# A change to a kernel

A Trainium2 kernel in raw Bass. Each change is traced through the code before it is run; then its result is given, and at the end why.

## The inputs

From the reference program:

~~~python
kernel_name = 'mk_macaron_d1_jaxref_r4_7f045b'
~~~

The reference program's inputs, by name, type and shape:

~~~text
L0_attn_hidden: float32 [8, 1024, 256]
L0_attn_Wk: float32 [64, 256]
L0_attn_Wv: float32 [64, 256]
L0_attn_Wq: float32 [64, 256]
L0_attn_Wo: float32 [256, 64]
L0_attn_ckw: float32 [64, 4]
L0_attn_ckb: float32 [64]
L0_attn_cvw: float32 [64, 4]
L0_attn_cvb: float32 [64]
L0_attn_cqw: float32 [64, 4]
L0_attn_cqb: float32 [64]
L0_attn_mW1: float32 [64, 64]
L0_attn_mW2: float32 [64, 64]
L0_attn_aW: float32 [64, 256]
L0_attn_ab: float32 [64]
L0_attn_eW: float32 [64, 256]
L0_attn_eb: float32 [64]
L0_attn_tW: float32 [64, 256]
L0_attn_tb: float32 [64]
L0_attn_norm_g: float32 [256]
L0_attn_gW: float32 [256, 256]
L0_attn_gb: float32 [256]
L0_ffn_gate_w: float32 [256, 8]
L0_ffn_w1: float32 [8, 256, 1024]
L0_ffn_w2: float32 [8, 1024, 256]
~~~

## The kernel

This version passes the check below. Parts that the changes do not touch are left out, as marked.

~~~python
from contextlib import ExitStack
import concourse.bass as bass
from concourse import mybir
F32 = mybir.dt.float32
BF16 = mybir.dt.bfloat16
I32 = mybir.dt.int32
ALU = mybir.AluOpType
ACT = mybir.ActivationFunctionType
AX = mybir.AxisListType
P = 128
B, S, H = 8, 1024, 256
D = 64
CH = 128
NCH = S // CH
TOK = B * S
NT = TOK // P
KH = H // P
E, F, CAP = 8, 1024, 320
# ... lines 19 to 24 left out
EPS = 1e-6
BIG = 16384.0
TAPS = 4
BW = B * CH
# ... lines 29 to 36 left out
def route(nc, sems, ctx, ps, t, name):
    def sem(n):
        return sems[n]
    def sb(n, shape, dt):
        return ctx.enter_context(nc.sbuf_tensor(f"{name}_{n}", shape, dt))
    logits, ones_row = t["logits"], t["ones_row"]
# ... lines 43 to 151 left out
def experts(nc, sems, ctx, ps, t, name, rows_dram, result_dram):
    def sem(n):
        return sems[n]
    def sb(n, shape, dt=F32):
        return ctx.enter_context(nc.sbuf_tensor(f"{name}_{n}", shape, dt))
# ... lines 157 to 161 left out
    spare = sb("spare", [P, 1])
# ... lines 163 to 197 left out
    with nc.Block() as block:
# ... lines 199 to 245 left out
        def _(dve):
            v = nc.vector
            def norm(g):
                dve.wait_ge(gathered, 16 * PT * (g + 1))
                for i in range(PT):
                    v.bn_stats(stats[:, i, :], rows[:, bass.ds(g * PT + i, 1), :].rearrange("p o h -> p (o h)")
                               ).then_inc(stats_done, 1)
                dve.wait_ge(stats_done, PT * (g + 1))
                v.memset(spare[:], 0.0)
                for i in range(PT):
                    v.bn_aggr(moments[:, i, :], stats[:, i, :]).then_inc(moments_done, 1)
                dve.wait_ge(moments_done, PT * (g + 1))
                v.tensor_scalar(var_eps[:], moments[:, :, 1], LN_EPS, None, ALU.add).then_inc(var_done, 1)
                dve.wait_ge(rstd_done, g + 1)
                for i in range(PT):
                    v.tensor_scalar(normed[:, i, :], rows[:, bass.ds(g * PT + i, 1), :].rearrange("p o h -> p (o h)"),
                                    moments[:, i, 0:1], rstd[:, i:i + 1], ALU.subtract,
                                    ALU.mult).then_inc(normed_ready, 1)
# ... lines 264 to 316 left out
        def _(pe):
            def logits(g, i):
                pe.wait_ge(turned_copied, PT * g + i + 1)
                for k in range(KH):
                    last = nc.tensor.matmul(ps[:, 5, i * E:(i + 1) * E], normedT[:, k, i * P:(i + 1) * P],
                                            t["gate_w"][:, k, :], start=(k == 0), stop=(k == KH - 1))
                return last
# ... lines 324 to 361 left out
def first_logits(nc, sems, ctx, ps, t, x_dram, xT_dram, x1_dram):
    def sem(n):
        return sems[n]
# ... lines 365 to 369 left out
    consts = sem("consts")
# ... lines 371 to 381 left out
    with nc.Block() as block:
# ... lines 383 to 401 left out
        def _(dve):
# ... lines 403 to 411 left out
            v.tensor_tensor(t["gate_c"][:], t["gate_w"][:], bc(mean[:].unsqueeze(1), [P, KH, E]),
                            ALU.subtract).then_inc(centred, 1)
            with dve.Fori(0, TOK // GROUP // 2) as n:
                for i in range(2):
                    dve.wait_ge(made, n * 2 + i + 1)
                    v.tensor_copy(t["logits"][:, bass.ds(n * (2 * PER) + i * PER, PER), :],
                                  ps[:, i, 0:PER * E].rearrange("p (n e) -> p n e", e=E)).then_inc(read, 1)
        @block.tensor
        def _(pe):
            pe.wait_ge(consts, 16 * len(loads))
# ... lines 422 to 440 left out
def memory_attention(nc, sems, ctx, ps, t, x_dram, out_dram, d):
    def sem(n):
        return sems[n]
    def sb(n, shape, dt=F32):
        return ctx.enter_context(nc.sbuf_tensor(f"att_{n}", shape, dt))
    def two(n, shape):
        return [sb(f"{n}{i}", shape) for i in range(2)]
    HALF = B // 2
    HW = HALF * CH
    w_kv, w_qq, w_ae = sb("w_kv", [P, KH, P]), sb("w_qq", [P, KH, P]), sb("w_ae", [P, KH, P])
    w_gt = sb("w_gt", [P, KH, H + D])
    w_o = sb("w_o", [D, H])
    conv_kv, conv_q = sb("conv_kv", [P, TAPS + 1]), sb("conv_q", [P, TAPS + 1])
    b_ae, b_t, b_g, norm_g = sb("b_ae", [P, 1]), sb("b_t", [P, D]), sb("b_g", [P, H]), sb("norm_g", [P, H])
    mean_a, mean_e = sb("mean_a", [P, P]), sb("mean_e", [P, P])
    fold, fold_low = sb("fold", [P, D]), sb("fold_low", [P, D])
    x_norm = sb("x_norm", [P, B, H])
# ... lines 458 to 493 stand in the diff
    x_turned, x_turned_copied = sem("x_turned"), sem("x_turned_copied")
    kv_made, kv_copied, q_made, q_copied = sem("kv_made"), sem("kv_copied"), sem("q_made"), sem("q_copied")
    kv_conv, q_conv, halo_kv, halo_q = sem("kv_conv"), sem("q_conv"), sem("halo_kv"), sem("halo_q")
    ae_made, ae_sig, rates_made, keep_ready, eta_ready = (sem(n) for n in ("ae_made", "ae_sig", "rates_made", "keep_ready", "eta_ready"))
    mom_ready, carry_ready, m_ready, ab_ready, ends_ready = (sem(n) for n in ("mom_ready", "carry_ready", "m_ready", "ab_ready", "ends_ready"))
    qab_ready, mix_ready = sem("qab_ready"), sem("mix_ready")
    gate_made, gate_read = sem("gate_made"), sem("gate_read")
    t_abs, t_exp, t_ln, t_soft, t_sum, theta_ready = (sem(n) for n in ("t_abs", "t_exp", "t_ln", "t_soft", "t_sum", "theta_ready"))
    k_turned, k_squared, km_ready, knorm_ready = (sem(n) for n in ("k_turned", "k_squared", "km_ready", "knorm_ready"))
    qk_made, p1_ready = sem("qk_made"), sem("p1_ready")
    pre_made, sig_ready, hid_ready, tmp_ready, slope_ready = (sem(n) for n in ("pre_made", "sig_ready", "hid_ready", "tmp_ready", "slope_ready"))
    hid_turned, hid_turned_copied, hid_m_ready = sem("hid_turned"), sem("hid_turned_copied"), sem("hid_m_ready")
    res_made, dpre_ready, squared, nsum_ready, small = (sem(n) for n in ("res_made", "dpre_ready", "squared", "nsum_ready", "small"))
    grad_w1_ready, grad_w2_ready = sem("grad_w1_ready"), sem("grad_w2_ready")
    pre2_made, sig2_ready, hid2_ready, hid2_ab_ready = (sem(n) for n in ("pre2_made", "sig2_ready", "hid2_ready", "hid2_ab_ready"))
    hh_made, p2_ready, ret_made, ret_copied = (sem(n) for n in ("hh_made", "p2_ready", "ret_made", "ret_copied"))
    state_made, state_copied, state_turned, w2_copied, gram_made, gram_copied = (
        sem(n) for n in ("state_made", "state_copied", "state_turned", "w2_copied", "gram_made", "gram_copied"))
    o_made, o_squared, o_meaned, o_rs_ready, gated_ready = (sem(n) for n in ("o_made", "o_squared", "o_meaned", "o_rs_ready", "gated_ready"))
    res_loaded, x2_ready, x2_stored, x2_turned, x2_turned_copied = (
        sem(n) for n in ("res_loaded", "x2_ready", "x2_stored", "x2_turned", "x2_turned_copied"))
    lg_made, lg_read = sem("lg_made"), sem("lg_read")
    x_v = x_dram.rearrange("(b c t) h -> c t b h", b=B, t=CH)
    out_v = out_dram.rearrange("(b c t) h -> c t b h", b=B, t=CH)
    def kmajor(a):
        return a.rearrange("(k p) n -> p k n", p=P)
    def step_of(a, c):
        return a[bass.ds(c, 1), :, :, :].rearrange("o t b h -> t (o b) h")
    loads = [(w_kv[:], kmajor(d["w_kv"])), (w_qq[:], kmajor(d["w_qq"])), (w_ae[:], kmajor(d["w_ae"])),
# ... lines 523 to 529 stand in the diff
        return pair.rearrange("p a (b n) -> p (a b) n", n=CH)
    with nc.Block() as block:
        @block.sync
        def _(sp):
            def load_x(c):
                sp.dma_start(x_norm[:], step_of(x_v, c)).then_inc(x_loaded, 16)
            def load_res(c):
                sp.dma_start(x_res[:], step_of(x_v, c)).then_inc(res_loaded, 16)
            def store(c):
                sp.wait_ge(x2_ready, 2 * c + 2)
                sp.dma_start(step_of(out_v, c), x_res[:]).then_inc(x2_stored, 16)
            load_x(0)
            for dst, src in loads:
                sp.dma_start(dst, src).then_inc(consts, 16)
# ... lines 544 to 546 left out
            with sp.Fori(0, NCH - 2) as c:
# ... lines 548 to 551 left out
                sp.wait_ge(x2_turned, 2 * c + 2)
                load_res(c + 1)
            store(NCH - 2)
            sp.wait_ge(x2_stored, 16 * (NCH - 1))
            sp.wait_ge(x2_turned, 2 * (NCH - 1))
            load_res(NCH - 1)
            store(NCH - 1)
            sp.wait_ge(x2_stored, 16 * NCH)
        @block.gpsimd
        def _(pool):
            g = nc.gpsimd
            def prep(c, par, first):
                pool.wait_ge(ab_ready, c + 1)
# ... lines 565 to 571 stand in the diff
                                bc(carry[:, :, CH - 1:CH], [P, B, D]), ALU.mult).then_inc(mix_ready, 1)
            def hidden(c, par, first):
                pool.wait_ge(hid_ready, c + 1)
                if not first:
                    pool.wait_ge(state_made, c)
                g.tensor_tensor(hid_m[:], bc(hid[:].unsqueeze(2), [P, B, 2, D]),
                                bc(ENDS[par][:].unsqueeze(3), [P, B, 2, D]), ALU.mult).then_inc(hid_m_ready, 1)
            def norm(c):
                pool.wait_ge(var_done, c + 1)
                g.tensor_tensor(rstd[:], var_eps[:], t["minus_half"][:, 0:B], ALU.pow).then_inc(rstd_done, 1)
# ... lines 582 to 584 left out
            def residual(c, par):
                pool.wait_ge(res_loaded, 16 * c + 16)
                for h in range(2):
                    n = slice(h * HALF, (h + 1) * HALF)
                    pool.wait_ge(o_meaned, 2 * c + h + 1)
                    g.tensor_tensor(o_rs[:, n], o_mean[:, n], t["minus_half"][:, n], ALU.pow).then_inc(o_rs_ready, 1)
                    pool.wait_ge(gated_ready, 2 * c + h + 1)
                    g.tensor_tensor(x_res[:, n, :], x_res[:, n, :], GATE[par][:, n, :], ALU.add).then_inc(x2_ready, 1)
            def step(c, par, first, last, norm_too=True):
                pool.wait_ge(ends_ready, c + 1)
# ... lines 595 to 603 left out
            norm(1)
            step(0, 0, True, False)
            with pool.Fori(0, NCH // 2 - 2) as i:
                step(i * 2 + 1, 1, False, False)
                step(i * 2 + 2, 0, False, False)
            step(NCH - 3, 1, False, False)
            step(NCH - 2, 0, False, False, norm_too=False)
            step(NCH - 1, 1, False, True, norm_too=False)
        @block.vector
        def _(dve):
            v = nc.vector
# ... lines 615 to 629 stand in the diff
                dve.wait_ge(stats_done, B * c + B)
                v.memset(spare[:], 0.0)
                for b in range(B):
# ... lines 633 to 649 stand in the diff
                for n, j in enumerate(range(TAPS - 2, -1, -1)):
                    for y, x, w, done in lanes:
                        dve.wait_ge(done, TAPS * c + n + 1)
                        v.scalar_tensor_tensor(y[:], x[:, :, j:j + CH], w[:, j:j + 1], y[:], ALU.mult,
                                               ALU.add).then_inc(done, 1)
                dve.wait_ge(kv_conv, TAPS * c + TAPS)
                v.tensor_copy(raw_kv[:, :, 0:TAPS - 1], raw_kv[:, :, CH:CH + TAPS - 1]).then_inc(halo_kv, 1)
                dve.wait_ge(q_conv, TAPS * c + TAPS)
                v.tensor_copy(raw_q[:, :, 0:TAPS - 1], raw_q[:, :, CH:CH + TAPS - 1]).then_inc(halo_q, 1)
            def momentum_scans(c, first):
                dve.wait_ge(eta_ready, c + 1)
                for b in range(B):
                    v.tensor_tensor_scan(mom[:, b, :], eta[:, b, :], t["ident"][:], 0.0, ALU.mult,
                                         ALU.add).then_inc(mom_ready, 1)
                if not first:
                    dve.wait_ge(mix_ready, 2 * c)
                for b in range(B):
                    v.tensor_tensor_scan(carry[D:P, b, :], eta[D:P, b, :], zeros[D:P, :], 1.0, ALU.mult,
                                         ALU.add).then_inc(carry_ready, 1)
            def memory_scans(c, par, first):
                dve.wait_ge(keep_ready, c + 1)
                dve.wait_ge(mom_ready, B * c + B)
                for b in range(B):
                    v.tensor_tensor_scan(M[par][:, b, :], keep[:, b, :], mom[:, b, :], 0.0, ALU.mult,
                                         ALU.add).then_inc(m_ready, 1)
# ... lines 675 to 683 left out
                v.tensor_copy(ENDS[par][:, :, 1:2], mom[:, :, CH - 1:CH]).then_inc(ends_ready, 1)
            def gates(c, par, pairs, first):
                if not first:
                    dve.wait_ge(x2_ready, 2 * c - 2)
                for i in pairs:
                    dve.wait_ge(gate_made, 4 * c + i + 1)
                    src = A if i % 2 else BB
                    v.tensor_tensor(GATE[par][:, 2 * i:2 * i + 2, :], src[:, :, 0:H],
                                    bc(b_g[:].unsqueeze(1), [P, 2, H]), ALU.add)
                    v.tensor_tensor(theta_pre[:, 2 * i:2 * i + 2, :], src[:, :, H:H + D],
                                    bc(b_t[:].unsqueeze(1), [P, 2, D]), ALU.add).then_inc(gate_read, 1)
# ... lines 695 to 702 left out
            def keys(c, par, first):
                dve.wait_ge(k_turned, c + 1)
                dve.wait_ge(ends_ready, c + 1)
# ... lines 706 to 708 left out
                v.tensor_reduce(KNORM[par][:], k_sq[:], AX.X, ALU.add).then_inc(knorm_ready, 1)
                dve.wait_ge(qk_made, c + 1)
                v.tensor_tensor(P1[par][:], wide(A), M[par][:], ALU.mult).then_inc(p1_ready, 1)
            def hidden(c, first):
# ... lines 713 to 716 left out
                v.tensor_tensor(hid[:], pre, sig_h[:], ALU.mult).then_inc(hid_ready, 1)
                dve.wait_ge(hid_ready, c + 1)
                v.scalar_tensor_tensor(slope[:], sig_h[:], 1.0, hid[:], ALU.subtract, ALU.mult).then_inc(tmp_ready, 1)
                dve.wait_ge(tmp_ready, c + 1)
                v.tensor_tensor(slope[:], sig_h[:], slope[:], ALU.subtract).then_inc(slope_ready, 1)
            def gradients(c, par):
                dve.wait_ge(res_made, c + 1)
                dve.wait_ge(slope_ready, c + 1)
                v.tensor_tensor(dpre[:], wide(C)[:, :, D:P], slope[:], ALU.mult).then_inc(dpre_ready, 1)
                dve.wait_ge(squared, 3 * c + 3)
                v.tensor_reduce(nsum[:], squares[:], AX.X, ALU.add).then_inc(nsum_ready, 1)
                dve.wait_ge(nsum_ready, c + 1)
                dve.wait_ge(knorm_ready, c + 1)
# ... lines 730 to 732 left out
                v.tensor_tensor(n3[:], n1[:], n2[:], ALU.add).then_inc(small, 1)
                dve.wait_ge(small, 4 * c + 3)
                v.tensor_scalar(n4[:], n3[:], 0.04, EPS * EPS, ALU.mult, ALU.max).then_inc(n_clipped, 1)
# ... lines 736 to 742 left out
                v.tensor_tensor(grad_w2[:], wide(C)[:, :, 0:D], bc(factor[:].unsqueeze(2), [P, B, D]),
                                ALU.mult).then_inc(grad_w2_ready, 1)
            def second_hidden(c, par):
                dve.wait_ge(sig2_ready, c + 1)
                v.tensor_tensor(hid2[:], wide(DD), sig_h2[:], ALU.mult).then_inc(hid2_ready, 1)
                dve.wait_ge(hid2_ready, c + 1)
                v.tensor_tensor(hid2_ab[:], hid2[:], AB[par][:], ALU.mult).then_inc(hid2_ab_ready, 1)
# ... lines 750 to 771 stand in the diff
                if not last:
                    convolve(c + 1, 1 - par, first)
                second_hidden(c, par)
                if not last:
                    momentum_scans(c + 1, False)
                second_scores(c, par)
                if not last:
                    memory_scans(c + 1, 1 - par, first)
                    gates(c + 1, 1 - par, range(4), first)
# ... lines 781 to 798 stand in the diff
                step(i * 2 + 2, 0, False, False)
# ... lines 800 to 805 stand in the diff
            def turned(c, first):
                if not first:
                    act.wait_ge(gate_made, 4 * c)
# ... lines 809 to 827 stand in the diff
                s.activation(keep[:], wide(BB), ACT.Copy, bias=1.0, scale=-0.1).then_inc(keep_ready, 1)
                act.wait_ge(rates_made, 2 * c + 2)
                s.activation(eta[:], wide(A), ACT.Copy, bias=0.05, scale=0.9).then_inc(eta_ready, 1)
            def thetas(c, first):
# ... lines 832 to 836 left out
                s.activation(theta_log[:], theta_log[:], ACT.Ln, bias=1.0).then_inc(t_ln, 1)
            def keys(c, first):
                act.wait_ge(km_ready, c + 1)
                if not first:
                    act.wait_ge(knorm_ready, c)
                s.activation(k_sq[:], wide(BB)[:, :, 0:D], ACT.Square).then_inc(k_squared, 1)
            def hidden(c, first):
                act.wait_ge(pre_made, c + 1)
                if not first:
                    act.wait_ge(slope_ready, c)
                s.activation(sig_h[:], C[:, 0, :].rearrange("p (b n) -> p b n", n=D),
# ... lines 848 to 854 stand in the diff
            def gradients(c):
                act.wait_ge(dpre_ready, c + 1)
                s.activation(squares[:, 1, :, :], wide(C)[:, :, 0:D], ACT.Square).then_inc(squared, 1)
                s.activation(squares[:, 2, :, :], dpre[:], ACT.Square).then_inc(squared, 1)
            def second_hidden(c):
                act.wait_ge(pre2_made, c + 1)
                s.activation(sig_h2[:], wide(DD), ACT.Sigmoid).then_inc(sig2_ready, 1)
# ... lines 862 to 919 stand in the diff
            step(0, 0, True, False)
            with act.Fori(0, NCH // 2 - 1) as i:
# ... lines 922 to 935 stand in the diff
                                                       x_norm[:, h * HALF + b, k * P:(k + 1) * P], t["ident"][:])
                    last.then_inc(x_turned, 1)
            def project(c, dst, w, done):
                for h in range(2):
                    for k in range(KH):
# ... lines 941 to 953 stand in the diff
                    for h in range(2):
                        last = mm(dst[:, h, :], w[:], sig_ae[:, h * HW:(h + 1) * HW], start=True, stop=True)
                    last.then_inc(rates_made, 1)
            def gates(c, pairs):
                for i in pairs:
                    dst = A if i % 2 else BB
                    if i == 0:
                        pe.wait_ge(keep_ready, c + 1)
                    elif i == 1:
# ... lines 963 to 965 left out
                    for j in range(2):
                        b = 2 * i + j
                        for k in range(KH):
                            last = mm(dst[:, j, 0:H + D], xT[:, k, b * CH:(b + 1) * CH], w_gt[:, k, :],
                                      start=(k == 0), stop=(k == KH - 1))
                    last.then_inc(gate_made, 1)
            def keys(c, par):
                pe.wait_ge(kv_conv, TAPS * c + TAPS)
                pe.wait_ge(gate_read, 4 * c + 3)
                for b in range(B):
                    last = nc.tensor.transpose(wide(BB)[:, b, :], KV[par][:, b, :], t["ident"][:])
                last.then_inc(k_turned, 1)
# ... lines 978 to 1000 stand in the diff
                pe.wait_ge(gram_copied, c + 1)
# ... lines 1002 to 1045 stand in the diff
                for b in range(B):
# ... lines 1047 to 1110 stand in the diff
            step(0, 0, True, False)
            with pe.Fori(0, NCH // 2 - 1) as i:
# ... lines 1113 to 1118 stand in the diff
            return whole.enter_context(nc.sbuf_tensor(n, shape, dt))
        ps = whole.enter_context(nc.psum_tensor("ps", [P, 8, 512], F32))
        t = {
            "ident": keep("ident", [P, P]), "iota": keep("iota", [P, P]), "partition": keep("partition", [P, 1]),
            "rank_of_expert": keep("rank_of_expert", [P, E]), "gate_w": keep("gate_w", [P, KH, E]),
            "gate_c": keep("gate_c", [P, KH, E]), "mean_w": keep("mean_w", [P, P]),
            "upper": keep("upper", [P, P], BF16), "ones_bf": keep("ones_bf", [P, P], BF16),
            "ones_row": keep("ones_row", [P, P]), "minus_half": keep("minus_half", [P, B]), "logits": keep("logits", [P, NT, E]),
# ... lines 1127 to 1129 left out
        for n in ("ident", "iota", "partition", "rank", "gate_w", "upper", "mean_w", "ones"):
            t["d_" + n] = d[n]
        x1 = nc.dram_tensor("x1", (TOK, H), F32, kind="Internal").ap()
        first = Semaphores(nc, sems, "first_")
# ... lines 1134 to 1194 left out
~~~

## The check

Each version is built for the chip and then run in the instruction-level simulator with its race detector on. The run must end, and the outputs must be finite and agree with the reference within bounds. A version can fail by a data race, a semaphore race, a deadlock, NaN or inf, wrong values, a read of memory that it has not written, or a refusal by the build. The simulator fills memory that was never written with NaN and refuses most reads of bytes that still belong to an earlier tile.

## Change 1, to the kernel above

~~~diff
--- before.py
+++ after.py
@@ -458,36 +458,37 @@
     stats, moments, var_eps, rstd = sb("stats", [P, B, 6]), sb("moments", [P, B, 2]), sb("var_eps", [P, B]), sb("rstd", [P, B])
     xT = sb("xT", [P, KH, BW])
     raw_kv, raw_q = sb("raw_kv", [P, B, TAPS - 1 + CH]), sb("raw_q", [P, B, TAPS - 1 + CH])
-    sig_ae = sb("sig_ae", [P, BW])
     keep, eta = sb("keep", [P, B, CH]), sb("eta", [P, B, CH])
     mom = sb("mom", [P, B, CH])
+    sig_ae = mom[:].rearrange("p b n -> p (b n)")
     carry = sb("carry", [P, B, CH])
     theta_pre, theta_log = sb("theta_pre", [P, B, D]), sb("theta_log", [P, B, D])
     theta_sum = sb("theta_sum", [P, B])
     k_sq = sb("k_sq", [P, B, D])
     zeros = sb("zeros", [P, CH])
     ab_start = sb("ab_start", [P, 1])
-    KV, Q, QAB = two("KV", [P, B, CH]), two("Q", [P, B, CH]), two("QAB", [P, B, CH])
+    Q = sb("Q", [P, B, CH])
+    KV, QAB = two("KV", [P, B, CH]), two("QAB", [P, B, CH])
     P1, M, AB = two("P1", [P, B, CH]), two("M", [P, B, CH]), two("AB", [P, B, CH])
     spare = sb("spare", [P, 1])
     KM, MIX = two("KM", [P, B, 2, D]), two("MIX", [P, B, P])
     GATE, ENDS = two("GATE", [P, B, H]), two("ENDS", [P, B, 2])
     THETA, KNORM = two("THETA", [P, B]), two("KNORM", [P, B])
     x_res = sb("x_res", [P, B, H])
-    state, read_w = sb("state", [P, B, 3 * D]), sb("read_w", [P, B, P])
+    state, read_w = two("state", [P, B, 3 * D]), sb("read_w", [P, B, P])
     sig_h, hid, slope = sb("sig_h", [P, B, D]), sb("hid", [P, B, D]), sb("slope", [P, B, D])
     hid_m = sb("hid_m", [P, B, 2, D])
     squares = sb("squares", [P, 3, B, D])
     dpre, grad_w1, grad_w2 = sb("dpre", [P, B, D]), sb("grad_w1", [P, B, 2, D]), sb("grad_w2", [P, B, D])
     nsum = sb("nsum", [P, 3, B])
     n1, n2, n3, n4, n5, factor = (sb(f"n{i}", [P, B]) for i in range(6))
-    hid2, hid2_ab, P2 = (sb(n, [P, B, CH]) for n in ("hid2", "hid2_ab", "P2"))
-    sig_h2 = hid2
+    hid2, hid2_ab = (sb(n, [P, B, CH]) for n in ("hid2", "hid2_ab"))
+    sig_h2 = P2 = hid2
     retrieved = sb("retrieved", [D, B, CH])
     o_sq = squares[:].rearrange("p a b n -> p (a b n)")[:, 0:HALF * H].rearrange("p (b n) -> p b n", n=H)
     o_sum, o_mean, o_rs = sb("o_sum", [P, B]), sb("o_mean", [P, B]), sb("o_rs", [P, B])
-    x2T = xT
-    consts, folded, started = sem("consts"), sem("folded"), sem("started")
+    x2T = sb("x2T", [P, KH, BW])
+    consts, folded = sem("consts"), sem("folded")
     x_loaded = sem("x_loaded")
     stats_done, moments_done, rstd_done, x_normed = sem("stats_done"), sem("moments_done"), sem("rstd_done"), sem("x_normed")
     var_done, n_clipped, powered = sem("var_done"), sem("n_clipped"), sem("powered")
@@ -523,7 +524,8 @@
              (w_gt[:], kmajor(d["w_gt"])), (w_o[:], d["w_o"]), (conv_kv[:], d["conv_kv"]), (conv_q[:], d["conv_q"]),
              (b_ae[:], d["b_ae"]), (b_t[:], d["b_t"]), (b_g[:], d["b_g"]), (norm_g[:], d["norm_g"]),
              (mean_a[:], d["mean_a"]), (mean_e[:], d["mean_e"]), (fold[:], d["fold"]), (fold_low[:], d["fold_low"]),
-             (state[0:D, :, 0:D], d["w1T"]), (state[0:D, :, D:2 * D], d["w1T"]), (state[0:D, :, 2 * D:3 * D], d["w2T"]),
+             (state[0][0:D, :, 0:D], d["w1T"]), (state[0][0:D, :, D:2 * D], d["w1T"]),
+             (state[0][0:D, :, 2 * D:3 * D], d["w2T"]),
              (read_w[0:D, :, 0:D], d["w2T"]), (read_w[D:P, :, 0:D], d["minus_i"]), (ab_start[:], d["ab_start"])]
     A, BB, C, DD = (ps[:, 2 * i:2 * i + 2, :] for i in range(4))
     def wide(pair):
@@ -565,7 +567,7 @@
                 pool.wait_ge(q_conv, TAPS * c + TAPS)
                 if not first:
                     pool.wait_ge(state_made, c - 1)
-                g.tensor_tensor(QAB[par][:], Q[par][:], AB[par][:], ALU.mult).then_inc(qab_ready, 1)
+                g.tensor_tensor(QAB[par][:], Q[:], AB[par][:], ALU.mult).then_inc(qab_ready, 1)
                 g.tensor_tensor(MIX[par][:, :, 0:D], bc(fold[:].unsqueeze(1), [P, B, D]),
                                 bc(AB[par][:, :, CH - 1:CH], [P, B, D]), ALU.mult).then_inc(mix_ready, 1)
                 g.tensor_tensor(MIX[par][:, :, D:P], bc(fold_low[:].unsqueeze(1), [P, B, D]),
@@ -615,15 +617,16 @@
             def start():
                 dve.wait_ge(consts, 16 * len(loads))
                 v.memset(zeros[:], 0.0).then_inc(folded, 1)
+                v.memset(spare[:], 0.0).then_inc(lg_read, 1)
                 v.memset(raw_kv[:, :, 0:TAPS - 1], 0.0).then_inc(halo_kv, 1)
                 v.memset(raw_q[:, :, 0:TAPS - 1], 0.0).then_inc(halo_q, 1)
                 v.memset(carry[0:D, :, :], 0.0).then_inc(folded, 1)
-                v.memset(state[D:P, :, :], 0.0).then_inc(folded, 1)
+                v.memset(state[0][D:P, :, :], 0.0).then_inc(folded, 1)
                 v.tensor_tensor(w_gt[:, :, 0:H], w_gt[:, :, 0:H], bc(norm_g[:].unsqueeze(1), [P, KH, H]),
                                 ALU.mult).then_inc(folded, 1)
                 v.tensor_tensor(b_g[:], b_g[:], norm_g[:], ALU.mult).then_inc(folded, 1)
                 dve.wait_ge(folded, 5)
-            def norm(c):
+            def moments_of(c):
                 dve.wait_ge(x_loaded, 16 * c + 16)
                 for b in range(B):
                     v.bn_stats(stats[:, b, :], x_norm[:, b, :]).then_inc(stats_done, 1)
@@ -633,17 +636,21 @@
                     v.bn_aggr(moments[:, b, :], stats[:, b, :]).then_inc(moments_done, 1)
                 dve.wait_ge(moments_done, B * c + B)
                 v.tensor_scalar(var_eps[:], moments[:, :, 1], LN_EPS, None, ALU.add).then_inc(var_done, 1)
+            def normalise(c):
                 dve.wait_ge(rstd_done, c + 1)
                 for b in range(B):
                     v.tensor_scalar(x_norm[:, b, :], x_norm[:, b, :], moments[:, b, 0:1], rstd[:, b:b + 1],
                                     ALU.subtract, ALU.mult).then_inc(x_normed, 1)
-            def convolve(c, par, first):
+            def convolve(c, par, first, very_first=False):
                 dve.wait_ge(kv_copied, c + 1)
                 dve.wait_ge(q_copied, c + 1)
                 if not first:
                     dve.wait_ge(state_made, c - 1)
+                    dve.wait_ge(hh_made, c - 1)
+                if not very_first:
                     dve.wait_ge(qab_ready, c)
-                lanes = [(KV[par], raw_kv, conv_kv, kv_conv), (Q[par], raw_q, conv_q, q_conv)]
+                    dve.wait_ge(qk_made, c)
+                lanes = [(KV[par], raw_kv, conv_kv, kv_conv), (Q, raw_q, conv_q, q_conv)]
                 for y, x, w, done in lanes:
                     v.tensor_scalar(y[:], x[:, :, TAPS - 1:TAPS - 1 + CH], w[:, TAPS - 1:TAPS], w[:, TAPS:TAPS + 1],
                                     ALU.mult, ALU.add).then_inc(done, 1)
@@ -750,22 +757,21 @@
             def second_scores(c, par):
                 dve.wait_ge(hh_made, c + 1)
                 v.tensor_tensor(P2[:], wide(C), M[par][:], ALU.mult).then_inc(p2_ready, 1)
-            def gated_output(c, par):
-                for h in range(2):
-                    n = slice(h * HALF, (h + 1) * HALF)
-                    dve.wait_ge(o_squared, B * c + HALF * (h + 1))
-                    v.tensor_scalar(o_mean[:, n], o_sum[:, n], 1.0 / H, EPS, ALU.mult, ALU.add).then_inc(o_meaned, 1)
-                    dve.wait_ge(o_rs_ready, 2 * c + h + 1)
-                    src = (C if h else DD).rearrange("p a (b n) -> p (a b) n", n=H)
-                    for b in range(HALF):
-                        bb = h * HALF + b
-                        last = v.scalar_tensor_tensor(GATE[par][:, bb, :], src[:, b, :], o_rs[:, bb:bb + 1],
-                                                      GATE[par][:, bb, :], ALU.mult, ALU.mult)
-                    last.then_inc(gated_ready, 1)
+            def gated_output(c, par, h):
+                n = slice(h * HALF, (h + 1) * HALF)
+                dve.wait_ge(o_squared, B * c + HALF * (h + 1))
+                v.tensor_scalar(o_mean[:, n], o_sum[:, n], 1.0 / H, EPS, ALU.mult, ALU.add).then_inc(o_meaned, 1)
+                dve.wait_ge(o_rs_ready, 2 * c + h + 1)
+                src = (BB if h else DD).rearrange("p a (b n) -> p (a b) n", n=H)
+                for b in range(HALF):
+                    bb = h * HALF + b
+                    last = v.scalar_tensor_tensor(GATE[par][:, bb, :], src[:, b, :], o_rs[:, bb:bb + 1],
+                                                  GATE[par][:, bb, :], ALU.mult, ALU.mult)
+                last.then_inc(gated_ready, 1)
             def logits(c):
                 dve.wait_ge(lg_made, c + 1)
                 v.tensor_copy(t["logits"][:].rearrange("p (b c) e -> p b c e", c=NCH)[:, :, bass.ds(c, 1), :],
-                              DD[:, 0, 0:B * E].rearrange("p (b o e) -> p b o e", o=1, e=E)).then_inc(lg_read, 1)
+                              C[:, 0, 0:B * E].rearrange("p (b o e) -> p b o e", o=1, e=E)).then_inc(lg_read, 1)
             def step(c, par, first, last, norm_too=True):
                 hidden(c, first)
                 gradients(c, par)
@@ -781,18 +787,24 @@
                     keys(c + 1, 1 - par, False)
                     thetas(c + 1, 1 - par)
                 if norm_too:
-                    norm(c + 2)
-                gated_output(c, par)
-                logits(c)
+                    moments_of(c + 2)
+                gated_output(c, par, 0)
+                if norm_too:
+                    normalise(c + 2)
+                gated_output(c, par, 1)
+                if not first:
+                    logits(c - 1)
             start()
-            norm(0)
-            convolve(0, 0, True)
+            moments_of(0)
+            normalise(0)
+            convolve(0, 0, True, True)
             momentum_scans(0, True)
             memory_scans(0, 0, True)
             gates(0, 0, range(4), True)
             keys(0, 0, True)
             thetas(0, 0)
-            norm(1)
+            moments_of(1)
+            normalise(1)
             step(0, 0, True, False)
             with dve.Fori(0, NCH // 2 - 2) as i:
                 step(i * 2 + 1, 1, False, False)
@@ -800,6 +812,7 @@
             step(NCH - 3, 1, False, False)
             step(NCH - 2, 0, False, False, norm_too=False)
             step(NCH - 1, 1, False, True, norm_too=False)
+            logits(NCH - 1)
         @block.scalar
         def _(act):
             s = nc.scalar
@@ -809,19 +822,21 @@
                 for h, src in enumerate((A, BB)):
                     act.wait_ge(x_turned, 2 * c + h + 1)
                     s.copy(xT[:, :, h * HW:(h + 1) * HW], src).then_inc(x_turned_copied, 1)
-            def projections(c):
+            def kv_projection(c):
                 act.wait_ge(halo_kv, c + 1)
                 act.wait_ge(kv_made, c + 1)
                 s.copy(raw_kv[:, :, TAPS - 1:], wide(A)).then_inc(kv_copied, 1)
+            def q_projection(c):
                 act.wait_ge(halo_q, c + 1)
                 act.wait_ge(q_made, c + 1)
                 s.copy(raw_q[:, :, TAPS - 1:], wide(BB)).then_inc(q_copied, 1)
+            def sigmoids(c, first):
+                act.wait_ge(ae_made, c + 1)
+                if not first:
+                    act.wait_ge(ends_ready, c)
+                s.activation(sig_ae, A.rearrange("p a n -> p (a n)"), ACT.Sigmoid,
+                             bias=b_ae[:, 0:1]).then_inc(ae_sig, 1)
             def rates(c, first):
-                act.wait_ge(ae_made, c + 1)
-                if not first:
-                    act.wait_ge(rates_made, 2 * c)
-                s.activation(sig_ae[:], A.rearrange("p a n -> p (a n)"), ACT.Sigmoid,
-                             bias=b_ae[:, 0:1]).then_inc(ae_sig, 1)
                 act.wait_ge(rates_made, 2 * c + 1)
                 if not first:
                     act.wait_ge(ab_ready, c)
@@ -848,7 +863,7 @@
                              ACT.Sigmoid).then_inc(sig_ready, 1)
             def hidden_turned(c, par, first):
                 act.wait_ge(hid_turned, c + 1)
-                s.copy(KV[par][0:D, :, :], wide(DD)[0:D, :, :]).then_inc(hid_turned_copied, 1)
+                s.copy(KV[par][0:D, :, :], wide(C)[0:D, :, :]).then_inc(hid_turned_copied, 1)
                 if not first:
                     act.wait_ge(o_squared, B * c)
                 s.activation(squares[:, 0, :, :], hid[:], ACT.Square).then_inc(squared, 1)
@@ -862,58 +877,68 @@
             def retrieve(c):
                 act.wait_ge(ret_made, c + 1)
                 s.copy(retrieved[:], wide(DD)[0:D, :, :]).then_inc(ret_copied, 1)
-            def new_state(c):
+            def new_state(c, par):
                 act.wait_ge(state_made, c + 1)
                 new = wide(C)
-                s.copy(state[:, :, 0:D], new[:, :, 0:D])
-                s.copy(state[:, :, D:3 * D], new).then_inc(state_copied, 1)
+                s.copy(state[1 - par][:, :, 0:D], new[:, :, 0:D])
+                s.copy(state[1 - par][:, :, D:3 * D], new).then_inc(state_copied, 1)
                 s.copy(read_w[0:D, :, 0:D], new[0:D, :, D:P]).then_inc(state_copied, 1)
-            def new_read(c):
-                act.wait_ge(state_turned, c + 1)
-                s.mul(read_w[D:P, :, D:P], wide(DD)[D:P, :, 0:D], -1.0).then_inc(w2_copied, 1)
-                act.wait_ge(gram_made, c + 2)
+            def new_turned(n):
+                act.wait_ge(state_turned, n + 1)
+                s.mul(read_w[D:P, :, D:P], wide(C)[D:P, :, 0:D], -1.0).then_inc(w2_copied, 1)
+            def new_gram(n):
+                act.wait_ge(gram_made, n + 1)
                 s.copy(read_w[0:D, :, D:P],
                        C[0:D, 0, :].rearrange("p (b n) -> p b n", n=D)).then_inc(gram_copied, 1)
-            def output_norms(c, first):
-                for h, src in enumerate((DD, C)):
-                    act.wait_ge(o_made, 2 * c + h + 1)
-                    if h or not first:
-                        act.wait_ge(o_squared, B * c + HALF * h)
-                    if not first:
-                        act.wait_ge(o_meaned, 2 * c)
-                    o = src.rearrange("p a (b n) -> p (a b) n", n=H)
-                    for b in range(HALF):
-                        bb = h * HALF + b
-                        s.activation(o_sq[:, b, :], o[:, b, :], ACT.Square,
-                                     accum_out=o_sum[:, bb:bb + 1]).then_inc(o_squared, 1)
-            def result_turned(c):
-                for h, src in enumerate((DD, C)):
-                    act.wait_ge(x2_turned, 2 * c + h + 1)
-                    s.copy(x2T[:, :, h * HW:(h + 1) * HW], src).then_inc(x2_turned_copied, 1)
+            def output_norms(c, first, h):
+                act.wait_ge(o_made, 2 * c + h + 1)
+                if h or not first:
+                    act.wait_ge(o_squared, B * c + HALF * h)
+                if not first:
+                    act.wait_ge(o_meaned, 2 * c)
+                o = (BB if h else DD).rearrange("p a (b n) -> p (a b) n", n=H)
+                for b in range(HALF):
+                    bb = h * HALF + b
+                    s.activation(o_sq[:, b, :], o[:, b, :], ACT.Square,
+                                 accum_out=o_sum[:, bb:bb + 1]).then_inc(o_squared, 1)
+            def result_turned(c, h):
+                act.wait_ge(x2_turned, 2 * c + h + 1)
+                s.copy(x2T[:, :, h * HW:(h + 1) * HW], DD).then_inc(x2_turned_copied, 1)
             def step(c, par, first, last):
                 hidden(c, first)
                 if not last:
                     turned(c + 1, False)
                 hidden_turned(c, par, first)
+                if not last:
+                    kv_projection(c + 1)
                 gradients(c)
-                if not last:
-                    projections(c + 1)
+                if not first:
+                    result_turned(c - 1, 0)
+                if not last:
+                    q_projection(c + 1)
+                if not first:
+                    result_turned(c - 1, 1)
+                if not last:
+                    sigmoids(c + 1, False)
+                new_state(c, par)
+                second_hidden(c)
+                new_turned(c + 1)
+                if not last:
                     rates(c + 1, False)
-                second_hidden(c)
+                new_gram(c + 1)
                 retrieve(c)
                 if not last:
                     keys(c + 1, False)
+                output_norms(c, first, 0)
+                output_norms(c, first, 1)
+                if not last:
                     thetas(c + 1, False)
-                new_state(c)
-                new_read(c)
-                output_norms(c, first)
-                result_turned(c)
-            act.wait_ge(started, 1)
-            s.mul(read_w[D:P, :, D:P], wide(DD)[D:P, :, 0:D], -1.0).then_inc(w2_copied, 1)
-            act.wait_ge(gram_made, 1)
-            s.copy(read_w[0:D, :, D:P], C[0:D, 0, :].rearrange("p (b n) -> p b n", n=D)).then_inc(gram_copied, 1)
+            new_turned(0)
+            new_gram(0)
             turned(0, True)
-            projections(0)
+            kv_projection(0)
+            q_projection(0)
+            sigmoids(0, True)
             rates(0, True)
             keys(0, True)
             thetas(0, True)
@@ -922,14 +947,18 @@
                 step(i * 2 + 1, 1, False, False)
                 step(i * 2 + 2, 0, False, False)
             step(NCH - 1, 1, False, True)
+            result_turned(NCH - 1, 0)
+            result_turned(NCH - 1, 1)
         @block.tensor
         def _(pe):
             mm = nc.tensor.matmul
-            def turn_x(c, first):
+            def turn_x(c, first, out_before=True):
                 for h, dst in enumerate((A, BB)):
                     pe.wait_ge(x_normed, B * c + HALF * (h + 1))
                     if not first:
                         pe.wait_ge(p1_ready if h == 0 else knorm_ready, c)
+                    if h == 1 and not first and out_before:
+                        pe.wait_ge(gated_ready, 2 * c - 2)
                     for b in range(HALF):
                         for k in range(KH):
                             last = nc.tensor.transpose(dst[:, k, b * CH:(b + 1) * CH],
@@ -941,13 +970,15 @@
                         last = mm(dst[:, h, :], w[:, k, :], xT[:, k, h * HW:(h + 1) * HW], start=(k == 0),
                                   stop=(k == KH - 1))
                 last.then_inc(done, 1)
-            def projections(c):
+            def kv_projection(c):
                 pe.wait_ge(x_turned_copied, 2 * c + 2)
                 project(c, A, w_kv, kv_made)
+            def q_projection(c):
                 project(c, BB, w_qq, q_made)
-            def rates(c):
+            def ae_projection(c):
                 pe.wait_ge(kv_copied, c + 1)
                 project(c, A, w_ae, ae_made)
+            def rates(c):
                 pe.wait_ge(ae_sig, c + 1)
                 pe.wait_ge(q_copied, c + 1)
                 for dst, w in ((BB, mean_a), (A, mean_e)):
@@ -978,23 +1009,22 @@
                 pe.wait_ge(q_conv, TAPS * c + TAPS)
                 pe.wait_ge(gate_read, 4 * c + 4)
                 for b in range(B):
-                    last = mm(wide(A)[:, b, :], KV[par][0:D, b, :], Q[par][0:D, b, :], start=True, stop=True)
+                    last = mm(wide(A)[:, b, :], KV[par][0:D, b, :], Q[0:D, b, :], start=True, stop=True)
                 last.then_inc(qk_made, 1)
             def hidden(c, par, first):
                 pe.wait_ge(kv_conv, TAPS * c + TAPS)
                 if not first:
                     pe.wait_ge(state_copied, 2 * c)
-                    pe.wait_ge(x2_turned_copied, 2 * c)
-                for b in range(B):
-                    last = mm(C[:, 0, b * D:(b + 1) * D], KV[par][0:D, b, :], state[0:D, b, 0:D], start=True, stop=True)
+                    pe.wait_ge(gram_copied, c + 1)
+                    pe.wait_ge(lg_read, c)
+                for b in range(B):
+                    last = mm(C[:, 0, b * D:(b + 1) * D], KV[par][0:D, b, :], state[par][0:D, b, 0:D], start=True, stop=True)
                 last.then_inc(pre_made, 1)
-            def hidden_turned(c, first):
+            def hidden_turned(c):
                 pe.wait_ge(consts, 16 * len(loads))
                 pe.wait_ge(hid_ready, c + 1)
-                if not first:
-                    pe.wait_ge(lg_read, c)
-                for b in range(B):
-                    last = nc.tensor.transpose(wide(DD)[0:D, b, :], hid[:, b, :], t["ident"][:])
+                for b in range(B):
+                    last = nc.tensor.transpose(wide(C)[0:D, b, :], hid[:, b, :], t["ident"][:])
                 last.then_inc(hid_turned, 1)
             def residual(c, par):
                 pe.wait_ge(hid_turned_copied, c + 1)
@@ -1002,44 +1032,46 @@
                 for b in range(B):
                     last = mm(wide(C)[:, b, :], KV[par][:, b, :], read_w[:, b, :], start=True, stop=True)
                 last.then_inc(res_made, 1)
-            def second_hidden(c, par):
+            def second_hidden(c, par, first):
                 pe.wait_ge(grad_w1_ready, c + 1)
                 pe.wait_ge(p1_ready, c + 1)
                 pe.wait_ge(qab_ready, c + 1)
-                for b in range(B):
-                    mm(wide(DD)[:, b, :], state[:, b, 0:2 * D], QAB[par][:, b, :], start=True, stop=False)
+                if not first:
+                    pe.wait_ge(x2_turned_copied, 2 * c)
+                for b in range(B):
+                    mm(wide(DD)[:, b, :], state[par][:, b, 0:2 * D], QAB[par][:, b, :], start=True, stop=False)
                     last = mm(wide(DD)[:, b, :], grad_w1[:, b, :, :].rearrange("p a n -> p (a n)"), P1[par][:, b, :],
                               start=False, stop=True)
                 last.then_inc(pre2_made, 1)
             def second_scores(c, par):
                 pe.wait_ge(hid2_ready, c + 1)
-                pe.wait_ge(grad_w2_ready, c + 1)
-                for b in range(B):
-                    last = mm(wide(C)[:, b, :], KV[par][0:D, b, :], hid2[0:D, b, :], start=True, stop=True)
+                for b in range(B):
+                    last = mm(wide(DD)[:, b, :], KV[par][0:D, b, :], hid2[0:D, b, :], start=True, stop=True)
                 last.then_inc(hh_made, 1)
-            def retrieve(c):
+            def retrieve(c, par):
                 pe.wait_ge(hid2_ab_ready, c + 1)
                 pe.wait_ge(p2_ready, c + 1)
                 for b in range(B):
-                    mm(wide(DD)[0:D, b, :], state[:, b, 2 * D:3 * D], hid2_ab[:, b, :], start=True, stop=False)
+                    mm(wide(DD)[0:D, b, :], state[par][:, b, 2 * D:3 * D], hid2_ab[:, b, :], start=True, stop=False)
                     last = mm(wide(DD)[0:D, b, :], grad_w2[:, b, :], P2[:, b, :], start=False, stop=True)
                 last.then_inc(ret_made, 1)
             def new_state(c, par):
                 pe.wait_ge(mix_ready, 2 * c + 2)
                 pe.wait_ge(km_ready, c + 1)
                 pe.wait_ge(hid_m_ready, c + 1)
+                pe.wait_ge(grad_w2_ready, c + 1)
                 for b in range(B):
                     dst = wide(C)[:, b, :]
-                    mm(dst, MIX[par][:, b, :], state[:, b, D:3 * D], start=True, stop=False, skip_group_check=True)
+                    mm(dst, MIX[par][:, b, :], state[par][:, b, D:3 * D], start=True, stop=False, skip_group_check=True)
                     mm(dst[:, 0:D], KM[par][:, b, :, :].rearrange("p a n -> p (a n)"), grad_w1[:, b, 0, :],
                        start=False, stop=False, skip_group_check=True)
                     last = mm(dst[:, D:P], hid_m[:, b, :, :].rearrange("p a n -> p (a n)"), grad_w2[:, b, :],
                               start=False, stop=True, skip_group_check=True)
                 last.then_inc(state_made, 1)
-            def turn_state(done):
-                for b in range(B):
-                    last = nc.tensor.transpose(wide(DD)[:, b, :], state[:, b, D:3 * D], t["ident"][:])
-                last.then_inc(done, 1)
+            def turn_state(st):
+                for b in range(B):
+                    last = nc.tensor.transpose(wide(C)[:, b, :], st[:, b, D:3 * D], t["ident"][:])
+                last.then_inc(state_turned, 1)
             def gram(n):
                 pe.wait_ge(consts, 16 * len(loads))
                 pe.wait_ge(w2_copied, n + 1)
@@ -1047,64 +1079,75 @@
                     w2 = read_w[D:P, b, D:P]
                     last = mm(C[0:D, 0, b * D:(b + 1) * D], w2, w2, start=True, stop=True)
                 last.then_inc(gram_made, 1)
-            def new_read(c):
-                pe.wait_ge(state_copied, 2 * c + 2)
-                pe.wait_ge(ret_copied, c + 1)
-                turn_state(state_turned)
-                gram(c + 1)
-            def outputs(c):
-                for h, dst in enumerate((DD, C)):
-                    if h:
-                        pe.wait_ge(gram_copied, c + 2)
-                    for b in range(HALF):
-                        last = mm(dst[:, b // 2, (b % 2) * H:(b % 2 + 1) * H], retrieved[:, h * HALF + b, :], w_o[:],
-                                  start=True, stop=True)
-                    last.then_inc(o_made, 1)
-            def turn_result(c):
-                for h, dst in enumerate((DD, C)):
-                    pe.wait_ge(x2_ready, 2 * c + h + 1)
-                    for b in range(HALF):
-                        for k in range(KH):
-                            last = nc.tensor.transpose(dst[:, k, b * CH:(b + 1) * CH],
-                                                       x_res[:, h * HALF + b, k * P:(k + 1) * P], t["ident"][:])
-                    last.then_inc(x2_turned, 1)
-            def logits(c):
+            def outputs(c, h, next_prep):
+                if h == 0:
+                    pe.wait_ge(ret_copied, c + 1)
+                elif next_prep:
+                    pe.wait_ge(knorm_ready, c + 2)
+                dst = BB if h else DD
+                for b in range(HALF):
+                    last = mm(dst[:, b // 2, (b % 2) * H:(b % 2 + 1) * H], retrieved[:, h * HALF + b, :], w_o[:],
+                              start=True, stop=True)
+                last.then_inc(o_made, 1)
+            def turn_result(c, h):
+                pe.wait_ge(x2_ready, 2 * c + h + 1)
+                if h:
+                    pe.wait_ge(x2_turned_copied, 2 * c + 1)
+                for b in range(HALF):
+                    for k in range(KH):
+                        last = nc.tensor.transpose(DD[:, k, b * CH:(b + 1) * CH],
+                                                   x_res[:, h * HALF + b, k * P:(k + 1) * P], t["ident"][:])
+                last.then_inc(x2_turned, 1)
+            def logits(c, grams):
                 pe.wait_ge(x2_turned_copied, 2 * c + 2)
+                pe.wait_ge(gram_copied, grams)
                 for b in range(B):
                     for k in range(KH):
-                        last = mm(DD[:, 0, b * E:(b + 1) * E], x2T[:, k, b * CH:(b + 1) * CH], t["gate_c"][:, k, :],
+                        last = mm(C[:, 0, b * E:(b + 1) * E], x2T[:, k, b * CH:(b + 1) * CH], t["gate_c"][:, k, :],
                                   start=(k == 0), stop=(k == KH - 1))
                 last.then_inc(lg_made, 1)
             def step(c, par, first, last):
                 hidden(c, par, first)
                 if not last:
-                    turn_x(c + 1, False)
-                hidden_turned(c, first)
-                if not last:
-                    projections(c + 1)
+                    turn_x(c + 1, False, not first)
+                hidden_turned(c)
+                if not last:
+                    kv_projection(c + 1)
                 residual(c, par)
+                if not first:
+                    turn_result(c - 1, 0)
+                if not last:
+                    q_projection(c + 1)
+                if not first:
+                    turn_result(c - 1, 1)
+                if not last:
+                    ae_projection(c + 1)
+                new_state(c, par)
+                second_hidden(c, par, first)
+                pe.wait_ge(state_copied, 2 * c + 2)
+                turn_state(state[1 - par])
                 if not last:
                     rates(c + 1)
-                second_hidden(c, par)
+                gram(c + 1)
+                second_scores(c, par)
                 if not last:
                     gates(c + 1, (0, 1))
-                second_scores(c, par)
+                retrieve(c, par)
                 if not last:
                     gates(c + 1, (2, 3))
-                retrieve(c)
-                new_state(c, par)
-                if not last:
                     keys(c + 1, 1 - par)
-                new_read(c)
-                outputs(c)
-                turn_result(c)
-                logits(c)
+                outputs(c, 0, not last)
+                outputs(c, 1, not last)
+                if not first:
+                    logits(c - 1, c + 2)
             pe.wait_ge(consts, 16 * len(loads))
             pe.wait_ge(folded, 5)
-            turn_state(started)
+            turn_state(state[0])
             gram(0)
             turn_x(0, True)
-            projections(0)
+            kv_projection(0)
+            q_projection(0)
+            ae_projection(0)
             rates(0)
             gates(0, range(4))
             keys(0, 0)
@@ -1113,6 +1156,10 @@
                 step(i * 2 + 1, 1, False, False)
                 step(i * 2 + 2, 0, False, False)
             step(NCH - 1, 1, False, True)
+            turn_result(NCH - 1, 0)
+            turn_result(NCH - 1, 1)
+            pe.wait_ge(lg_read, NCH)
+            logits(NCH - 1, NCH + 1)
 def build(nc, d):
     with ExitStack() as sems, ExitStack() as whole:
         def keep(n, shape, dt=F32):
~~~

### Trace

**1. The diff in order.**
- Buffers: `sig_ae` becomes a view of `mom`. `Q` goes from two buffers to one, `state` from one to two, `P2` aliases `hid2`, `x2T` gets its own 8 KiB, and `started` is dropped.
- Loads fill `state[0]`; pool `prep` reads `Q[:]`.
- DVE: an extra `lg_read` increment in `start`; `norm` split into `moments_of` and `normalise`; `convolve` gains `hh_made` and `qk_made` waits; `gated_output` runs per half with sources DD/BB; `logits` reads C and runs a step late.
- ACT: projections split; `hidden_turned` and `new_turned` read C; output norms read DD/BB; `result_turned` reads DD and is a step late; new order.
- PE: state transpose and hidden transpose move to C; `second_scores` moves to DD; `new_state` goes before `second_hidden`; results and logits are delayed.
- Banks: A 0-1, BB 2-3, C 4-5, DD 6-7.

**2. Space.** The attention buffers now total 206804 bytes per partition (the two `state` buffers 12288, `x2T` 8192, `GATE` 16384, P1/M/AB 24576 among them). The printed `keep` tensors add 4804, giving 211608. The Trainium skill puts about 208 KiB within reach. The change itself is +14336 − 12288 = +2048. Lines 1127-1129 are left out, so the room of about 1,200 bytes cannot be fully confirmed. The printed lines show no overflow.

**3. `sig_ae` over `mom`.** Can the sigmoid overwrite live `mom`? `sigmoids(c)` waits `ends_ready, c`. That increment is on the DVE copy of `mom[:, :, CH-1:CH]`, which follows the scans reading `mom` on the FIFO Vector queue. In the other direction the scan waits `eta_ready, c+1`, and eta waits `rates_made, 2c+2`, so PE has read `sig_ae`. Both directions hold.

**4. Single `Q`.** `convolve(1, ..., True)` waits `qab_ready, 1` and `qk_made, 1`: both readers of Q for chunk 0 are finished. `convolve(0)` has `very_first` and no earlier reader. For c=3 the values are 3 and 3. Ordered.

**5. `new_state` before `second_hidden`.** Which guards relied on the old order? QAB[par] at c=2 needs `second_hidden(0)` finished, and `state_made, 1` no longer says so. But `prep` also waits `q_conv`, and `convolve(2)` waits `hh_made, 1`, which comes after `second_hidden(0)` on PE, where matmuls complete in order. `new_state` reads `grad_w1` with no `grad_w1_ready` wait. It does wait `grad_w2_ready`, issued at the end of the DVE's `gradients`. The line writing `grad_w1` is left out.

**6. `state` pair.** Step 0 reads `state[0]`, and `new_state(0, 0)` writes all partitions of `state[1]`. Step 1 reads `state[1]` after `state_copied, 2`. Step 1 then rewrites `state[0]` after `state_made, 2`, which PE issues after `retrieve(0)`. In order.

**7. Counts.** `state_turned`: the initial transpose gives 1, and step c gives c+2; `new_turned(c+1)` waits c+2. `gram_made` and `w2_copied` run likewise. `lg_read`: the memset gives 1, and `logits(n)` gives n+2. `hidden(1)` waits 1, `hidden(2)` waits 2 (`logits(0)` read), and the final wait of 8 means `logits(6)` has been read. They match. `hidden(0)` has no `gram_copied` wait, but `kv_conv` depends on `kv_copied`, which ACT increments after `new_gram(0)`.

**8. DD by hand, step 1.** `turn_result(0,0)` waits `x2_ready, 1`, after the gate multiply read DD. Half 1 waits `x2_turned_copied, 1`. `second_hidden(1)` waits 2. `second_scores` waits `hid2_ready, 2`, after the DVE read DD. `retrieve` waits `p2_ready`. The write order into DD is guarded.

**9. Consumers of the moved banks.** Does each reader follow its writer?
- Hidden transpose: PE `wide(C)[0:D, b, :]`, ACT `wide(C)[0:D, :, :]`. Match.
- State transpose: PE `wide(C)`, ACT `wide(C)[D:P, :, 0:D]`. Match.
- Logits: PE `C[:, 0, ...]`, DVE `C[:, 0, 0:B * E]`. Match.
- Outputs: PE `BB if h else DD`, and the same expression in the ACT and DVE readers. Match.
- Second scores: PE now writes `mm(wide(DD)[:, b, :], KV[par][0:D, b, :], hid2[0:D, b, :], ...)` and increments `hh_made`. The DVE reader stands as an unchanged line: `v.tensor_tensor(P2[:], wide(C), M[par][:], ALU.mult).then_inc(p2_ready, 1)`. It reads C, not DD. This does not match.

**10. What C holds there, step 0.** PE order: `new_state(0)` into C, `second_hidden(0)` into DD, `turn_state(state[1])` into all of `wide(C)`, then `gram(1)` into `C[0:D, 0, ...]`, then `second_scores(0)` into DD. When `hh_made` reaches 1, banks 4-5 hold the transposed state with a Gram matrix in the lower half of bank 4. All of it is written and finite. So `P2` becomes state times the memory decay, rather than the scores of the keys against `hid2`. `retrieve(0, par)` feeds it into `wide(DD)[0:D, ...]` with `grad_w2`, then overwrites the scores, which nobody read. The same happens in steps 1 to 7.

**11. Could a race be reported before that?** The next PE write to C is `hidden(1)` in step 1 or `logits(c-1)`; both follow `retrieve`, which waits `p2_ready`. So no write races with the wrong read. ACT's `new_gram(c+1)` reads bank 4 while DVE may be reading it, and nothing prints an order between them: `eta_ready` comes before `new_gram`. The Trainium skill's PSUM page counts two engines reading one bank and quadrant at once as a collision. No byte is changed by either read, so whether the detector reports it depends on its rule and timing.

**12. `P2` over `hid2`.** P2's write waits `hh_made`, so PE has read `hid2`; the `hid2_ab` product precedes it on the DVE queue. ACT's next `sig_h2` waits `pre2_made`, after `retrieve` on PE. That alias is sound.

**13. Weighing.** The stale `wide(C)` in the DVE's `second_scores` is met on every schedule from step 0 and corrupts the retrieved output, then the residual and the routing logits. The values stay finite. The read-read bank overlap in step 11 is possible only as a secondary report. The forecast is wrong values.

Verdict before the run: it gives wrong values (chance of passing: 3 in 100).

### Result

The version failed with a data race.

~~~text
PsumBankConflict: PSUM bank conflict (core 0): DVE READ(ps) and the earlier Activation READ(ps) both use PSUM bank 4, partitions 0-31, and nothing orders them: the earlier instruction is Activation instruction #119 and engine DVE is only synchronized with Activation instructions through #118.
Prior Instruction I-2729 : ACT TensorCopy wait:S[att_gram_made]>=2 out=[dt.float32@att_read_w_set+64:[[1024, 64], [128, 8], [1, 64]]] in=[dt.float32@ps_set+2048:[[4096, 64], [1, 512]]]  update:S[att_gram_copied]++1
Current Instruction I-1764 : DVE TensorTensor wait:S[att_hh_made]>=1 out=[dt.float32@att_hid2_set:[[1024, 128], [1, 1024]]] in=[dt.float32@ps_set+2048:[[4096, 128], [1, 1024]], dt.float32@att_M0_set:[[1024, 128], [1, 1024]]] op=AluOpType.mult  update:S[att_p2_ready]++1
~~~

## Trying a fix

Step 9 found this fault: instruction I-1764, the DVE product waiting for `att_hh_made`, still reads `wide(C)`. Its read of bank 4 meets ACT's Gram copy I-2729, Activation #119, while DVE is synchronized only through #118. The product must read `wide(DD)`, where PE now writes the scores.

~~~diff
--- before.py
+++ after.py
@@ -757,5 +757,5 @@
             def second_scores(c, par):
                 dve.wait_ge(hh_made, c + 1)
-                v.tensor_tensor(P2[:], wide(C), M[par][:], ALU.mult).then_inc(p2_ready, 1)
+                v.tensor_tensor(P2[:], wide(DD), M[par][:], ALU.mult).then_inc(p2_ready, 1)
             def gated_output(c, par, h):
                 n = slice(h * HALF, (h + 1) * HALF)
~~~

`hh_made` follows PE's score matmuls into DD, and `retrieve` waits for `p2_ready` before writing there again, so the read is ordered and correct. ACT reads DD only before `hid2_ready` and after `ret_made`. Counts and space are unchanged. C then passes from Gram to logits behind `gram_copied`. The remaining risk lies in another bank or buffer hand-over hidden by this early stop, or in a left-out line; the printed waits order the ones recounted. Chance of passing: 88 in 100.

The patched version failed with a data race.

~~~text
RaceCondition: Single-core race (core 0)
WRITE(att_hid2) without proper synchronization with prior op READ(att_hid2) which is DVE instruction #310, but this WRITE is only synchronized with DVE instructions through #309.
Prior Instruction I-1744 : DVE TensorTensor wait:S[att_hid2_ready]>=1 out=[dt.float32@att_hid2_ab_set:[[1024, 128], [1, 1024]]] in=[dt.float32@att_hid2_set:[[1024, 128], [1, 1024]], dt.float32@att_AB0_set:[[1024, 128], [1, 1024]]] op=AluOpType.mult  update:S[att_hid2_ab_ready]++1
Current Instruction I-1764 : DVE TensorTensor wait:S[att_hh_made]>=1 out=[dt.float32@att_hid2_set:[[1024, 128], [1, 1024]]] in=[dt.float32@ps_set+3072:[[4096, 128], [1, 1024]], dt.float32@att_M0_set:[[1024, 128], [1, 1024]]] op=AluOpType.mult  update:S[att_p2_ready]++1
~~~

### A second try, on top of the first

The first fault is gone: I-1764 now reads `ps` at 3072, which is DD, and no bank conflict is reported. A second fault that it hid shows. The change's `sig_h2 = P2 = hid2` makes I-1764 write `hid2`. DVE instruction #310, I-1744, reads it for `hid2_ab`. The wait on `hh_made` carries PE's wait on `hid2_ready`, which covers the `hid2` write and so only #309; `second_scores` on PE does not wait for `hid2_ab_ready`. The scans between the two signal other semaphores that DVE has not waited on. Step 12 relied on queue order, which the detector does not accept here. A repair must order the P2 write after #310. A DVE wait on `hid2_ab_ready`, count `c + 1`, does so and keeps the shared buffer.

~~~diff
--- before.py
+++ after.py
@@ -757,4 +757,5 @@
             def second_scores(c, par):
                 dve.wait_ge(hh_made, c + 1)
+                dve.wait_ge(hid2_ab_ready, c + 1)
                 v.tensor_tensor(P2[:], wide(DD), M[par][:], ALU.mult).then_inc(p2_ready, 1)
             def gated_output(c, par, h):
~~~

`hid2_ab_ready` rises once per chunk, in `second_hidden`, which DVE issues earlier in the same step, so count `c + 1` is reachable and covers #310. The wait adds no cycle and no space. The other new overlaps have waits: `sig_ae` on `ends_ready`, `Q` on `qab_ready` and `qk_made`, `x2T` through `x2_turned`. A further same-engine hazard, possibly against a left-out line, remains the main risk. Chance of passing: 87 in 100.

The patched version passed the check.

The last run confirms both edits together: the bank conflict was gone after the first edit, and the added wait answers the `att_hid2` race; the patched version was not run on a chip. The patch cures both faults and keeps the change, including the shared `hid2` buffer. The second try lists `x2T` among the new overlaps, but the change ended an overlap there: `x2T` was `xT` before and now has its own buffer.

## Why change 1 failed

By the message and the Trainium skill's PSUM page, two engines on one bank and quadrant must be ordered, reads included. Before the change DVE also read C, but `retrieve` waited for `p2_ready`, and the later Gram followed it on PE.

The second message's rule, here for two DVE instructions, is that a write over bytes an earlier instruction of the same engine reads needs a wait or an explicit drain. Previously `P2` had its own buffer.

A chip would be harmed by the first fault: an overlap raises PSUM_COLLISION and can corrupt data, and without overlap `P2` is still built from the wrong bank (not run). For the second fault only the detector's report is shown: both instructions are on the in-order DVE queue, and no run here shows that a chip would get wrong data from that pair.

The trace in hindsight. Steps 9 and 10 found the faulty line, and step 11 found the very pair. Step 11 then discounted it: "No byte is changed by either read, so whether the detector reports it depends on its rule and timing." Step 13 relied on that and called the overlap "possible only as a secondary report".

The PSUM page cited there says that reads against reads collide. The check printed above lists a data race as a way to fail. The missing order is fixed by the waits, and it arises in step 0, long before any output can be compared. So the race had to rank first.

Step 12 called the `P2` alias sound because the `hid2_ab` product "precedes it on the DVE queue". That is queue order only. The first patched version failed on this pair once the bank was corrected, and the patched version, with its wait on `hid2_ab_ready`, passed.

To carry over. When a change moves a matmul result to other PSUM banks, check that every reader moved with it. For a reader left behind, list who else touches the old bank: an unordered read by a second engine in the same bank and 32-partition quadrant is itself a conflict, and here it was reported before any values were compared. When a change makes two buffers one, look for a wait or an explicit drain between the last read and the new write, even on one engine.
